# A change to a kernel

A Trainium2 kernel in Tile for eight cores. Each change is traced through the code before it is run; then its result is given, and at the end why.

## The inputs

From the reference program:

~~~python
kernel_name = 'mk_adaln_d1_jaxref_r4_de4731'
~~~

The reference program's inputs, by name, type and shape, before any split over the cores:

~~~text
L0_attn_x: bfloat16 [4, 1024, 512]
L0_attn_qn_g: bfloat16 [512]
L0_attn_qn_b: bfloat16 [512]
L0_attn_kvn_g: bfloat16 [512]
L0_attn_kvn_b: bfloat16 [512]
L0_attn_Wq: bfloat16 [512, 512]
L0_attn_bq: bfloat16 [512]
L0_attn_Wkv: bfloat16 [512, 1024]
L0_attn_bkv: bfloat16 [1024]
L0_attn_Wo: bfloat16 [512, 512]
L0_attn_bo: bfloat16 [512]
L0_attn_ln_g: bfloat16 [32]
L0_attn_ln_b: bfloat16 [32]
L0_ffn_w_gate: bfloat16 [2048, 512]
L0_ffn_w_up: bfloat16 [2048, 512]
L0_ffn_w_down: bfloat16 [512, 2048]
L0_c: bfloat16 [4, 512]
L0_wmod: bfloat16 [512, 3072]
~~~

## The kernel

This version passes the check below.

~~~python
from contextlib import ExitStack
import numpy as np
import ml_dtypes
import concourse.bass as bass
from concourse import mybir
from concourse.libnrt import (
    TRN2_NUM_CORES_PER_NODE,
    PhysicalAddress,
    get_dma_mask_from_physical,
    logical_to_physical_core_id,
)
from concourse.kernels.custom_comms.operand import DstId, remote_transfer
BF = mybir.dt.bfloat16
F32 = mybir.dt.float32
I32 = mybir.dt.int32
ALU = mybir.AluOpType
AF = mybir.ActivationFunctionType
ET = mybir.EngineType
ALL = [list(range(8))]
NODE = TRN2_NUM_CORES_PER_NODE
SHIFT = 36.0
SCALE = 32.0 ** -0.5
def input_shard_spec():
    b = ("core_a", "core_b")
    e = ("core_a", "core_b", "hbm")
    return {
        "L0_attn_x": (b, None, None),
        "L0_ffn_w_gate": (e, None),
        "L0_ffn_w_up": (e, None),
        "L0_ffn_w_down": (None, e),
    }
def _tables():
    bf = ml_dtypes.bfloat16
    f = np.float32
    ident = np.eye(128, dtype=f)
    blk = np.kron(np.eye(4, dtype=f), np.ones((32, 32), f))
    cen = ident - blk / 32.0
    rot = np.zeros((128, 128), f)
    for i in range(64):
        rot[2 * i, 2 * i + 1] = -1.0
        rot[2 * i + 1, 2 * i] = 1.0
    cr = cen @ rot
    sel = np.kron(np.eye(4, dtype=f), np.ones((32, 1), f))
    selb = np.zeros((128, 512), f)
    for h in range(64):
        selb[h, 32 * (h % 16):32 * (h % 16) + 32] = 1.0
    consts = np.concatenate([ident, cen.T, cr.T, sel, selb], axis=1).astype(bf)
    freq = (np.arange(0, 32, 2, dtype=f) / f(32)) * np.log(f(30000.0)).astype(f)
    trig, mask = [], []
    for p in range(2):
        pos = (2 * np.arange(512) + p).astype(f)
        ang = (pos[:, None] * freq[None, :]).astype(f).astype(np.float64)
        ang = np.tile(np.repeat(ang, 2, axis=1), (1, 4)).T
        k = np.arange(128)[:, None]
        q = np.arange(128)[None, :]
        own = (k <= q).astype(f)
        oth = (k <= q).astype(f) if p == 1 else (k < q).astype(f)
        trig.append(np.concatenate([np.cos(ang), np.sin(ang)], axis=1))
        mask.append(np.concatenate([own, oth], axis=1))
    core = np.zeros((8, 4, 132), f)
    for r in range(8):
        core[r, r // 2, 0:128] = 1.0
        core[r, :, 128] = 0.25 if r in (0, 1, 6, 7) else 0.0
        core[r, :, 129] = 1.0 if r in (4, 5) else 0.0
    return consts, np.concatenate(trig, axis=0).astype(f), np.concatenate(mask, axis=0).astype(bf), core.reshape(32, 132)
def _phys(arm, rank):
    me = arm.logical
    return logical_to_physical_core_id(me - me % 8 + rank, arm.node_id_4, trn_type="TRN2")
def _send(cc, arm, rank, sem, src, dst):
    pd = _phys(arm, rank)
    mask = get_dma_mask_from_physical(arm.pa.phys, pd)
    pa = PhysicalAddress.from_phys(pd)
    cc.remote_dma_fused([remote_transfer(
        dst_ids=[DstId(rid=pa.rid, pnc=pa.pnc)], dma_engine_mask=mask,
        remote_sem=sem.sem, src=src, dst=dst)])
def _nmask(arm, src_rank, dst_rank):
    return bin(get_dma_mask_from_physical(_phys(arm, src_rank), _phys(arm, dst_rank))).count("1")
def kernel(tc, ins, outs):
    nc = tc.nc
    I = {k[3:]: v[:] for k, v in ins.items()}
    PE, V, S, G, SY = nc.tensor, nc.vector, nc.scalar, nc.gpsimd, nc.sync
    consts_np, trig_np, mask_np, core_np = _tables()
    d_const = nc.inline_tensor(consts_np, name="tab_const")
    d_trig = nc.inline_tensor(trig_np, name="tab_trig")
    d_mask = nc.inline_tensor(mask_np, name="tab_mask")
    d_core = nc.inline_tensor(core_np, name="tab_core")
    pid = nc.sync.partition_id()
    par = pid % 2
    PSUM = bass.MemoryType.PSUM
    with ExitStack() as es:
        pool = es.enter_context(tc.sbuf_pool(name="sb", bufs=1))
        wk = es.enter_context(tc.sbuf_pool(name="wk", bufs=2))
        psa = es.enter_context(tc.tile_pool(name="psa", bufs=3, space=PSUM))
        psv = es.enter_context(tc.tile_pool(name="psv", bufs=1, space=PSUM))
        pss = es.enter_context(tc.tile_pool(name="pss", bufs=2, space=PSUM))
        def sb(name, shape, dt=BF):
            return pool.tile(shape, dt, name=name)
        def pA(shape=(128, 512), dt=F32):
            return psa.tile(list(shape), dt, name="pa", tag="pa")
        def pS(shape=(128, 2, 512), dt=F32):
            return pss.tile(list(shape), dt, name="ps", tag="ps")
        x_sb = sb("x_sb", [128, 4, 512])
        rows = sb("rows", [40, 128])
        cst = sb("cst", [128, 900])
        trig = sb("trig", [128, 2, 512], F32)
        mtab = sb("mtab", [128, 2, 128])
        wm = sb("wm", [128, 4, 1024])
        wms = sb("wms", [128, 4, 256])
        core = sb("core", [4, 132], F32)
        wq = sb("wq", [128, 4, 512])
        wkk = sb("wkk", [128, 4, 512])
        wv = sb("wv", [128, 4, 512])
        wo = sb("wo", [128, 4, 512])
        wgu = sb("wgu", [128, 2, 2, 512])
        wg, wu = wgu[:, 0], wgu[:, 1]
        wd = sb("wd", [128, 4, 256])
        brow = sb("brow", [1, 1024])
        mine = sb("mine", [128, 3072])
        ev = [sb(f"ev{i}", [128, 8, 1024]) for i in range(3)]
        KV = 4 * 256 + 2 * 528
        kv = [sb(f"kv{f}", [128, KV]) for f in range(2)]
        kvr = [sb(f"kvr{f}", [128, KV]) for f in range(2)]
        fl_s = sb("fl_s", [1, 16], F32)
        fl_r = sb("fl_r", [1, 8, 16], F32)
        mm_s = sb("mm_s", [4, 2, 256])
        mm_r = sb("mm_r", [4, 8, 2, 256])
        ys = nc.dram_tensor("ys_gather", [4, 4, 128, 2, 512], BF, kind="Internal")
        cc = es.enter_context(tc.collective(
            replica_groups=ALL, shared_outs=[*[e[:] for e in ev], *[k[:] for k in kvr], mm_r[:], fl_r[:], ys[:]], sems=12))
        with tc.manual_schedule(engines={ET.PE, ET.Activation, ET.DVE, ET.SP}):
            def v4(ap):
                return ap.rearrange("(k p) -> k p", p=128)
            G.dma_start(out=rows[0:16, :], in_=I["c"].rearrange("b (k p) -> (b k) p", p=128))
            SY.dma_start(out=cst[:], in_=d_const[:, :])
            SY.dma_start(out=x_sb[:], in_=I["attn_x"][0].rearrange("(j p two) d -> p j (two d)", j=4, two=2)[:, :, bass.ds(par * 512, 512)])
            wmv = I["wmod"].rearrange("(k p) n -> p k n", p=128)
            SY.dma_start(out=wm[:], in_=wmv[:, :, 0:1024])
            SY.dma_start(out=core[:], in_=d_core[bass.ds(pid * 4, 4), :])
            wkvv = I["attn_Wkv"].rearrange("(k p) n -> p k n", p=128)
            for i, n in enumerate(["attn_qn_g", "attn_qn_b", "attn_kvn_g", "attn_kvn_b", "attn_bq"]):
                G.dma_start(out=rows[16 + 4 * i:20 + 4 * i, :], in_=v4(I[n]))
            G.dma_start(out=rows[36:40, :], in_=v4(I["attn_bkv"][0:512]))
            lnrow = sb("lnrow", [2, 128])
            for i, n in enumerate(["attn_ln_g", "attn_ln_b"]):
                G.dma_start(out=lnrow[i:i + 1, :].rearrange("o (a d) -> o a d", a=4), in_=I[n].unsqueeze(0).unsqueeze(0).to_broadcast([1, 4, 32]))
            SY.dma_start(out=wg, in_=I["ffn_w_gate"].rearrange("(h p) d -> p h d", p=128))
            SY.dma_start(out=wu, in_=I["ffn_w_up"].rearrange("(h p) d -> p h d", p=128))
            SY.dma_start(out=wkk[:], in_=wkvv[:, :, 0:512])
            SY.dma_start(out=wd[:], in_=I["ffn_w_down"].rearrange("(k p) n -> p k n", p=128))
            SY.dma_start(out=wq[:], in_=I["attn_Wq"].rearrange("(k p) n -> p k n", p=128))
            SY.dma_start(out=trig[:], in_=d_trig[bass.ds(par * 128, 128), :].rearrange("p (c t) -> p c t", c=2))
            SY.dma_start(out=wv[:], in_=wkvv[:, :, 512:1024])
            SY.dma_start(out=wms[:], in_=wmv[:, :, bass.ds(pid * 256 + 1024, 256)])
            SY.dma_start(out=mtab[:], in_=d_mask[bass.ds(par * 128, 128), :].rearrange("p (c t) -> p c t", c=2))
            G.dma_start(out=brow[:, 0:512], in_=I["attn_bkv"][512:1024].unsqueeze(0))
            G.dma_start(out=brow[:, 512:1024], in_=I["attn_bo"].unsqueeze(0))
            SY.dma_start(out=wo[:], in_=I["attn_Wo"].rearrange("(k p) n -> p k n", p=128))
            ident = cst[:, 0:128]
            cenT = cst[:, 128:256]
            crT = cst[:, 256:384]
            sel = cst[:, 384:388]
            selb = cst[0:64, 388:900]
            ones_r = sb("ones_r", [1, 128])
            V.memset(ones_r[:], 1.0)
            for f in range(2):
                V.memset(kv[f][:, 1024:KV].rearrange("p (j h e) -> p j h e", j=2, h=16)[:, :, :, 32:33], 1.0)
            st1 = sb("st1", [128, 4, 2], F32)
            st2 = sb("st2", [128, 4, 2], F32)
            h_sb = sb("h_sb", [128, 4, 512])
            hnT = sb("hnT", [128, 4, 512])
            ca1 = sb("ca1", [128, 512])
            sa = sb("sa", [128, 512])
            c16 = sb("c16", [128, 16], F32)
            s_hi = sb("s_hi", [128, 4, 4])
            s_lo = sb("s_lo", [128, 4, 4])
            sbb = sb("sbb", [128, 4, 128])
            onehot = sb("onehot", [4, 128])
            nshift = sb("nshift", [128, 1], F32)
            V.memset(nshift[:], -SHIFT)
            ones_c = sb("ones_c", [128, 1], F32)
            V.memset(ones_c[:], 1.0)
            def stats(j, src, st):
                bs = wk.tile([128, 6], F32, name="bs")
                V.bn_stats(out=bs[:], in_=src[:, j, :])
                V.bn_aggr(out=st[:, j, :], in_=bs[:])
            def rsq_steps(v, y, t, it=2):
                V.tensor_scalar(out=t[:].bitcast(I32), in0=v.bitcast(I32), scalar1=1, scalar2=None, op0=ALU.logical_shift_right)
                yield
                V.tensor_scalar(out=y[:].bitcast(I32), in0=t[:].bitcast(I32), scalar1=-1.0, scalar2=float(0x5F3759DF), op0=ALU.mult, op1=ALU.add)
                yield
                for _ in range(it):
                    V.tensor_tensor(out=t[:], in0=y[:], in1=y[:], op=ALU.mult)
                    yield
                    V.scalar_tensor_tensor(out=t[:], in0=t[:], scalar=-0.5, in1=v, op0=ALU.mult, op1=ALU.mult)
                    yield
                    V.scalar_tensor_tensor(out=y[:], in0=t[:], scalar=1.5, in1=y[:], op0=ALU.add, op1=ALU.mult)
                    yield
            def run(*gens):
                gens = list(gens)
                while gens:
                    for g in list(gens):
                        try:
                            next(g)
                        except StopIteration:
                            gens.remove(g)
            def chain(*gens):
                for g in gens:
                    yield from g
            def rstd4(st, nm):
                v = wk.tile([128, 4], F32, name="rsv")
                y, t = sb("rs_y" + nm, [128, 4], F32), sb("rs_t" + nm, [128, 4], F32)
                V.tensor_scalar(out=v[:], in0=st[:, :, 1], scalar1=1e-5, scalar2=0.0, op0=ALU.add, op1=ALU.add)
                return y, rsq_steps(v[:], y, t)
            pc = pA((128, 16), BF)
            PE.transpose(pc[:], rows[0:16, :], ident[0:16, 0:16])
            pob = pA((128, 4), F32)
            ohc = sb("ohc", [128, 4], F32)
            for j in range(3):
                stats(j, x_sb, st1)
            V.tensor_copy(out=c16[:], in_=pc[:])
            th = sb("th", [128, 16], F32)
            S.activation(out=th[:], in_=c16[:], func=AF.Tanh, scale=0.5)
            V.tensor_copy(out=onehot[:], in_=core[:, 0:128])
            PE.matmul(pob[:], lhsT=onehot[:], rhs=ident[0:4, 0:4], start=True, stop=True)
            stats(3, x_sb, st1)
            sl = sb("sl", [128, 16], F32)
            sown = sb("sown", [128, 4, 4], F32)
            sown1 = sb("sown1", [128, 4], F32)
            shv = s_hi[:].rearrange("p k b -> p b k")
            def cchain():
                V.scalar_tensor_tensor(out=sl[:], in0=th[:], scalar=1.0, in1=c16[:], op0=ALU.add, op1=ALU.mult)
                yield
                V.tensor_copy(out=ohc[:], in_=pob[:])
                yield
                V.tensor_scalar(out=shv, in0=sl[:].rearrange("p (b k) -> p b k", b=4), scalar1=0.5, scalar2=0.0, op0=ALU.mult, op1=ALU.add)
                yield
                V.tensor_tensor(out=sown[:], in0=s_hi[:], in1=ohc[:].unsqueeze(1).to_broadcast([128, 4, 4]), op=ALU.mult)
                yield
                V.reduce_sum(out=sown1[:], in_=sown[:], axis=mybir.AxisListType.X)
                yield
                V.tensor_copy(out=sbb[:], in_=sown1[:].unsqueeze(2).to_broadcast([128, 4, 128]))
                yield
                V.scalar_tensor_tensor(out=s_lo[:].rearrange("p k b -> p b k"), in0=sl[:].rearrange("p (b k) -> p b k", b=4), scalar=0.5, in1=shv, op0=ALU.mult, op1=ALU.subtract)
            r1, g1 = rstd4(st1, "a")
            run(cchain(), g1)
            for m, dst in ((1, ca1), (0, sa)):
                p = pA()
                for k in range(4):
                    PE.matmul(p[:], lhsT=sbb[:, k, :], rhs=wm[:, k, 512 * m:512 * m + 512], start=k == 0, stop=k == 3)
                if m == 1:
                    S.add(out=dst[:], in_=p[:], add=1.0)
                else:
                    S.copy(out=dst[:], in_=p[:])
            for j in range(4):
                V.tensor_scalar(out=h_sb[:, j], in0=x_sb[:, j], scalar1=st1[:, j, 0:1], scalar2=r1[:, j:j + 1], op0=ALU.subtract, op1=ALU.mult)
            colt = sb("colt", [128, 26], F32)
            pc = pA((128, 48), BF)
            PE.transpose(pc[:, 0:40], rows[0:40, :], ident[0:40, 0:40])
            PE.transpose(pc[:, 40:42], lnrow[:], ident[0:2, 0:2])
            V.tensor_copy(out=colt[:], in_=pc[:, 16:42])
            qg, qb, kg, kb = (colt[:, 4 * i:4 * i + 4] for i in range(4))
            lng, lnb = colt[:, 24:25], colt[:, 25:26]
            qkb = sb("qkb", [128, 2, 4])
            V.tensor_copy(out=qkb[:, 0], in_=qb)
            V.tensor_copy(out=qkb[:, 1], in_=kb)
            for h in range(2):
                pt = pA((128, 1024), BF)
                for n, w in enumerate((wg, wu)):
                    for k in range(4):
                        PE.transpose(pt[:, n * 512 + k * 128:n * 512 + k * 128 + 128], w[:, h, 128 * k:128 * k + 128], ident)
                S.copy(out=mine[:, 1024 * h:1024 * h + 1024], in_=pt[:])
            for j in range(4):
                V.tensor_tensor(out=h_sb[:, j], in0=h_sb[:, j], in1=ca1[:], op=ALU.mult)
                V.tensor_tensor(out=h_sb[:, j], in0=h_sb[:, j], in1=sa[:], op=ALU.add)
                stats(j, h_sb, st2)
            waits = []
            pt = pA((128, 1024), BF)
            for h in range(2):
                for k in range(4):
                    PE.transpose(pt[:, h * 512 + k * 128:h * 512 + k * 128 + 128], wd[:, k, 128 * h:128 * h + 128], ident)
            S.mul(out=mine[:, 2048:3072], in_=pt[:], mul=0.5)
            for i in range(3):
                n = cc.remote_dma_broadcast_einops(ev[i][:], mine[:, 1024 * i:1024 * i + 1024], remote_sem=cc.sems[7 + i], repeat="R p f -> S p R f")
                waits.append((cc.sems[7 + i], n, ev[i][:]))
            pb = pA((128, 8), F32)
            bqk = sb("bqk", [128, 8], F32)
            for g in range(4):
                for k in range(4):
                    PE.matmul(pb[:, 4 + g:5 + g], lhsT=wkk[:, k, 128 * g:128 * g + 128], rhs=qkb[:, 1, k:k + 1], start=k == 0, stop=k == 3)
            for k in range(4):
                G.tensor_scalar(out=wkk[:, k], in0=wkk[:, k], scalar1=kg[:, k:k + 1], scalar2=0.0, op0=ALU.mult, op1=ALU.add)
            for g in range(4):
                for k in range(4):
                    PE.matmul(pb[:, g:g + 1], lhsT=wq[:, k, 128 * g:128 * g + 128], rhs=qkb[:, 0, k:k + 1], start=k == 0, stop=k == 3)
            for k in range(4):
                G.tensor_scalar(out=wq[:, k], in0=wq[:, k], scalar1=qg[:, k:k + 1], scalar2=0.0, op0=ALU.mult, op1=ALU.add)
            bv2 = sb("bv2", [1, 512])
            def v_prep():
                pv = pA((1, 512), F32)
                for k in range(4):
                    PE.matmul(pv[:], lhsT=qkb[:, 1, k:k + 1], rhs=wv[:, k, :], start=k == 0, stop=False)
                PE.matmul(pv[:], lhsT=ones_r[:, 0:1], rhs=brow[:, 0:512], start=False, stop=True)
                S.copy(out=bv2[:], in_=pv[:])
                for k in range(4):
                    G.tensor_scalar(out=wv[:, k], in0=wv[:, k], scalar1=kg[:, k:k + 1], scalar2=0.0, op0=ALU.mult, op1=ALU.add)
            v_prep()
            if True:
                pm = pA((4, 256), F32)
                for i in range(8):
                    PE.matmul(pm[:], lhsT=(s_hi if i < 4 else s_lo)[:, i % 4, :], rhs=wms[:, i % 4, :], start=i == 0, stop=i == 7)
                m0 = wk.tile([4, 256], F32, name="m0", bufs=1)
                m1 = wk.tile([4, 256], F32, name="m1", bufs=1)
                m2 = wk.tile([4, 256], F32, name="m2", bufs=1)
                S.copy(out=m0[:], in_=pm[:])
            r2, g2_ = rstd4(st2, "b")
            run(g2_)
            for j in range(4):
                hn = wk.tile([128, 512], BF, name="hn")
                V.tensor_scalar(out=hn[:], in0=h_sb[:, j], scalar1=st2[:, j, 0:1], scalar2=r2[:, j:j + 1], op0=ALU.subtract, op1=ALU.mult)
                pt = pA((128, 4, 128), BF)
                for k in range(4):
                    PE.transpose(pt[:, k, :], hn[:, 128 * k:128 * k + 128], ident)
                S.copy(out=hnT[:, :, 128 * j:128 * j + 128], in_=pt[:])
            V.tensor_tensor(out=bqk[:], in0=pb[:], in1=colt[:, 16:24], op=ALU.add)
            ep = sb("ep", [128, 4], F32)
            V.tensor_tensor(out=ep[:], in0=st2[:, :, 0], in1=st2[:, :, 0], op=ALU.mult)
            V.tensor_tensor(out=ep[:], in0=ep[:], in1=st2[:, :, 1], op=ALU.add)
            V.tensor_scalar(out=ep[:], in0=ep[:], scalar1=1e-20, scalar2=512.0 * SCALE / 1e-5, op0=ALU.max, op1=ALU.mult)
            V.reciprocal(out=ep[:], in_=ep[:])
            def mod_dve():
                V.tensor_scalar(out=m1[:], in0=m0[:], scalar1=0.0, scalar2=2.0, op0=ALU.is_ge, op1=ALU.mult)
                V.scalar_tensor_tensor(out=m2[:], in0=m0[:], scalar=-1.0, in1=m0[:], op0=ALU.mult, op1=ALU.max)
                V.tensor_scalar(out=m2[:], in0=m2[:], scalar1=core[:, 128:129], scalar2=0.0, op0=ALU.max, op1=ALU.add)
                V.tensor_scalar(out=m1[:], in0=m1[:], scalar1=-1.0, scalar2=0.0, op0=ALU.add, op1=ALU.add)
                V.tensor_tensor(out=m0[:], in0=m1[:], in1=m2[:], op=ALU.mult)
                V.tensor_scalar(out=m0[:], in0=m0[:], scalar1=core[:, 129:130], scalar2=0.0, op0=ALU.add, op1=ALU.add)
                V.tensor_copy(out=mm_s[:, 0], in_=m0[:])
                V.tensor_tensor(out=mm_s[:, 1], in0=m0[:], in1=mm_s[:, 0], op=ALU.subtract)
                n0 = cc.remote_dma_broadcast_einops(mm_r[:].rearrange("p r c n -> p r (c n)"), mm_s[:].rearrange("p c n -> p (c n)"), remote_sem=cc.sems[0], repeat="R p f -> S p R f")
                waits.append((cc.sems[0], n0, mm_r[:]))
                yield
            run(mod_dve())
            qT = sb("qT", [128, 4, 512])
            kTv = [kv[f][:, 0:1024].rearrange("p (g t) -> p g t", g=4) for f in range(2)]
            vAv = [kv[f][:, 1024:KV].rearrange("p (j h e) -> p j h e", j=2, h=16) for f in range(2)]
            kTr = [kvr[f][:, 0:1024].rearrange("p (g t) -> p g t", g=4) for f in range(2)]
            vAr = [kvr[f][:, 1024:KV].rearrange("p (j h e) -> p j h e", j=2, h=16) for f in range(2)]
            Q = {}
            def proj(w, f):
                wt, off = (wkk, 4) if w == "k" else (wq, 0)
                t0 = 256 * f
                t1 = wk.tile([128, 4, 256], BF, name="t1")
                t2 = wk.tile([128, 4, 256], BF, name="t2")
                tr = [trig[:, c, t0:t0 + 256].unsqueeze(1).to_broadcast([128, 2, 256]) for c in range(2)]
                for gp in range(2):
                    pa = pA((128, 2, 256))
                    A = wk.tile([128, 2, 256], F32, name="Aqk", bufs=3)
                    for g in (2 * gp, 2 * gp + 1):
                        for k in range(4):
                            PE.matmul(pa[:, g % 2], lhsT=wt[:, k, 128 * g:128 * g + 128], rhs=hnT[:, k, t0:t0 + 256], start=k == 0, stop=k == 3)
                    for g in (2 * gp, 2 * gp + 1):
                        S.activation(out=A[:, g % 2], in_=pa[:, g % 2], func=AF.Identity, bias=bqk[:, off + g:off + g + 1])
                    G.tensor_tensor(out=t2[:, 2 * gp:2 * gp + 2], in0=A[:], in1=tr[1], op=ALU.mult)
                    V.tensor_tensor(out=t1[:, 2 * gp:2 * gp + 2], in0=A[:], in1=tr[0], op=ALU.mult)
                Q[w, f] = (t1, t2)
                yield
            def rot(w, f):
                t1, t2 = Q[w, f]
                pr = pS((128, 4, 256))
                if f == 0:
                    rc = wk.tile([128, 4, 256], F32, name="rc" + w, bufs=1)
                elif w == "k":
                    rc = wgu[:].rearrange("p a b d -> p (a b d)").bitcast(F32).rearrange("p (g t) -> p g t", g=4)
                else:
                    rc = wkk[:].rearrange("p a d -> p (a d)").bitcast(F32).rearrange("p (g t) -> p g t", g=4)
                sq = wk.tile([128, 4, 256], BF, name="sq" + w, bufs=1)
                for gp in range(2):
                    PE.matmul(pr[:, 2 * gp:2 * gp + 2], lhsT=cenT, rhs=t1[:, 2 * gp:2 * gp + 2], start=True, stop=False)
                    PE.matmul(pr[:, 2 * gp:2 * gp + 2], lhsT=crT, rhs=t2[:, 2 * gp:2 * gp + 2], start=False, stop=True)
                S.activation(out=sq[:], in_=pr[:], func=AF.Square)
                S.copy(out=rc[:], in_=pr[:])
                Q[w, f] = (rc, sq)
                yield
            def var(f):
                pq = pA((128, 2, 2, 16))
                vv = wk.tile([128, 2, 2, 16], F32, name="vv", bufs=1)
                for i, w in enumerate("kq"):
                    rc, sq = Q[w, f]
                    for j in range(2):
                        for g in range(4):
                            PE.matmul(pq[:, j, i, 4 * g:4 * g + 4], lhsT=sq[:, g, 128 * j:128 * j + 128], rhs=sel, start=True, stop=True)
                V.scalar_tensor_tensor(out=vv[:].rearrange("p j w h -> p j (w h)"), in0=pq[:].rearrange("p j w h -> p j (w h)"), scalar=1.0 / 32.0,
                                       in1=ep[:, 2 * f:2 * f + 2].unsqueeze(2).to_broadcast([128, 2, 32]), op0=ALU.mult, op1=ALU.add)
                y = wk.tile([128, 2, 2, 16], F32, name="rs_yqk", bufs=1)
                t = wk.tile([128, 2, 2, 16], F32, name="rs_tqk", bufs=1)
                yield from (rsq_steps(vv[:].rearrange("p j w h -> p (j w h)"), y[:].rearrange("p j w h -> p (j w h)"), t[:].rearrange("p j w h -> p (j w h)")))
                rr = wk.tile([128, 2, 2, 2, 16], BF, name="rr", bufs=1)
                V.tensor_copy(out=rr[:, :, :, 0, :], in_=y[:])
                V.tensor_tensor(out=rr[:, :, :, 1, :], in0=y[:], in1=rr[:, :, :, 0, :], op=ALU.subtract)
                Q["rr", f] = rr
                yield
            def bct(f):
                rr = Q["rr", f]
                prr = pA((64, 2, 128), BF)
                for j in range(2):
                    PE.transpose(prr[:, j, :], rr[:, j].rearrange("p w c h -> p (w c h)"), ident)
                rrT = wk.tile([64, 256], BF, name="rrT", bufs=1)
                V.tensor_copy(out=rrT[:], in_=prr[:].rearrange("h j t -> h (j t)"))
                Q["rrT", f] = rrT
                yield
            def scale(w, f):
                rrT, rc = Q["rrT", f], Q[w, f][0]
                o = 0 if w == "k" else 32
                t0 = 256 * f
                for gp in range(2):
                    pg = pA((128, 2, 256))
                    for g2 in range(2):
                        g = 2 * gp + g2
                        PE.matmul(pg[:, g2], lhsT=selb[o:o + 32, 128 * g:128 * g + 128], rhs=rrT[o:o + 32, :], start=True, stop=True, tile_position=(o, 0))
                    if w == "k":
                        V.scalar_tensor_tensor(out=kTv[f][:, 2 * gp:2 * gp + 2, :], in0=pg[:], scalar=lng, in1=rc[:, 2 * gp:2 * gp + 2], op0=ALU.mult, op1=ALU.mult)
                    else:
                        q_ = wk.tile([128, 2, 256], F32, name="Aqk", bufs=3)
                        V.scalar_tensor_tensor(out=q_[:], in0=pg[:], scalar=lng, in1=rc[:, 2 * gp:2 * gp + 2], op0=ALU.mult, op1=ALU.mult)
                        V.tensor_scalar(out=qT[:, 2 * gp:2 * gp + 2, t0:t0 + 256], in0=q_[:], scalar1=lnb, scalar2=0.0, op0=ALU.add, op1=ALU.add)
                    yield
            def v_gen(f):
                for j in range(2):
                    pa = pA()
                    for k in range(4):
                        PE.matmul(pa[:], lhsT=hnT[:, k, 256 * f + 128 * j:256 * f + 128 * j + 128], rhs=wv[:, k, :], start=k == 0, stop=False)
                    PE.matmul(pa[:], lhsT=ones_r[:], rhs=bv2[:], start=False, stop=True)
                    S.copy(out=vAv[f][:, j, :, 0:32], in_=pa[:].rearrange("p (h e) -> p h e", h=16))
                    yield
            def exchange(f):
                for arm in tc.SwitchCoreId([ET.Pool], n=NODE):
                    r = arm.logical % 8
                    _send(cc, arm, r ^ 1, cc.sems[1 + f], kv[f][:], kvr[f][:])
                    cc.wait_inc(cc.sems[1 + f], _nmask(arm, r ^ 1, r), acquire=[kvr[f][:]])
                yield
            ga = sb("ga", [128, 512], F32)
            gb = sb("gb", [128, 512], F32)
            cbsb = sb("cbsb", [128, 8], F32)
            x2 = sb("x2", [128, 4, 512], F32)
            def mod_rest():
                for s0, dst in ((0, ga), (6, gb)):
                    p = pA()
                    for c in range(2):
                        PE.matmul(p[:], lhsT=onehot[:], rhs=mm_r[:, s0:s0 + 2, c, :], start=c == 0, stop=c == 1)
                    S.copy(out=dst[:], in_=p[:])
                pc = pA((128, 8))
                for i in range(8):
                    s0 = (4 if i < 4 else 2) + (i % 4) // 2
                    for c in range(2):
                        PE.matmul(pc[:, i:i + 1], lhsT=mm_r[:, s0, c, 128 * (i % 2):128 * (i % 2) + 128], rhs=onehot[:, 0:1], start=c == 0, stop=c == 1)
                V.tensor_copy(out=cbsb[:], in_=pc[:])
                yield
            lall = sb("lall", [128, 4, 2, 8], F32)
            h2T = h_sb
            def normalise(po, hh, atok, l):
                ao = wk.tile([128, 8, 33], F32, name="ao")
                V.tensor_copy(out=ao[:], in_=po[:])
                V.reciprocal(out=l, in_=ao[:, :, 32])
                V.tensor_tensor(out=atok[:, :, 2 * hh:2 * hh + 2, :].rearrange("p g r e -> p r g e"),
                                in0=ao[:, :, 0:32].rearrange("p (r g) e -> p r g e", r=2),
                                in1=l.rearrange("p (r g) -> p r g", r=2).unsqueeze(3).to_broadcast([128, 2, 4, 32]), op=ALU.mult)
            def out_proj(jq, atok):
                pt = pA((128, 4, 128), BF)
                for g in range(4):
                    PE.transpose(pt[:, g, :], atok[:, g].rearrange("p r e -> p (r e)"), ident)
                aT = wk.tile([128, 4, 128], BF, name="aT")
                V.tensor_copy(out=aT[:], in_=pt[:])
                yield
                yield
                pa = pA()
                for g in range(4):
                    PE.matmul(pa[:], lhsT=aT[:, g, :], rhs=wo[:, g, :], start=g == 0, stop=False)
                PE.matmul(pa[:], lhsT=ones_r[:], rhs=brow[:, 512:1024], start=False, stop=True)
                tf = wk.tile([128, 512], F32, name="Aqk", bufs=3)
                V.tensor_tensor(out=tf[:], in0=pa[:], in1=ga[:], op=ALU.mult)
                V.tensor_tensor(out=x2[:, jq], in0=tf[:], in1=x_sb[:, jq], op=ALU.add)
                yield jq
            def attn(jqs):
                units = [(jq, hh) for jq in jqs for hh in range(2)]
                state = {}
                todo = []
                def av(job):
                    jq, hh, n, n_kb, s, j, pt = job
                    if n == 0:
                        state["po"] = psv.tile([128, 8, 33], F32, name="po", tag="pv")
                    po = state["po"]
                    vt = (vAv, vAr)[s][j // 2]
                    for rr in range(2):
                        for g in range(4):
                            PE.matmul(po[:, rr * 4 + g, :], lhsT=pt[:, rr, g, :], rhs=vt[:, j % 2, 4 * g + 2 * hh + rr, :],
                                      start=n == 0 and rr == 0 and g == 0, stop=n == n_kb - 1 and rr == 1 and g == 3, skip_group_check=True)
                    if n == n_kb - 1:
                        if hh == 0:
                            state["atok"] = wk.tile([128, 4, 4, 32], BF, name="hn")
                        normalise(po, hh, state["atok"], lall[:, jq, hh, :])
                        if hh == 1:
                            state["out"] = out_proj(jq, state["atok"])
                def out_step():
                    if "out" in state:
                        try:
                            return next(state["out"])
                        except StopIteration:
                            del state["out"]
                for jq, hh in units:
                    kbs = [(s, j) for j in range(jq, -1, -1) for s in (0, 1)]
                    for n, (s, j) in enumerate(kbs):
                        kt = (kTv, kTr)[s][j // 2]
                        ps = pS()
                        for g in range(4):
                            for rr in range(2):
                                r = 2 * hh + rr
                                PE.matmul(ps[:, rr, 128 * g:128 * g + 128], lhsT=kt[32 * r:32 * r + 32, g, 128 * (j % 2):128 * (j % 2) + 128],
                                          rhs=qT[32 * r:32 * r + 32, g, 128 * jq:128 * jq + 128], start=True, stop=True, tile_position=(32 * r, 0))
                        pt = wk.tile([128, 2, 4, 128], BF, name="pt", bufs=6)
                        S.activation(out=pt[:].rearrange("p r g q -> p r (g q)"), in_=ps[:], func=AF.Exp, scale=SCALE, bias=nshift[:])
                        if j == jq:
                            pv_ = pt[:].rearrange("p r g q -> p (r g) q")
                            V.tensor_tensor(out=pv_, in0=pv_, in1=mtab[:, s, :].unsqueeze(1).to_broadcast([128, 8, 128]), op=ALU.mult)
                        todo.append((jq, hh, n, len(kbs), s, j, pt))
                        done = out_step()
                        if len(todo) > 3:
                            av(todo.pop(0))
                        yield done
                while todo:
                    done = out_step()
                    av(todo.pop(0))
                    yield done
                while "out" in state:
                    yield out_step()
            def ln2(f):
                st = wk.tile([128, 2, 2], F32, name="st3")
                for b in range(2):
                    bs = wk.tile([128, 6], F32, name="bs")
                    V.bn_stats(out=bs[:], in_=x2[:, 2 * f + b])
                    V.bn_aggr(out=st[:, b, :], in_=bs[:])
                    yield
                v = wk.tile([128, 2], F32, name="rsv2")
                r, t = wk.tile([128, 2], F32, name="rs_y2"), wk.tile([128, 2], F32, name="rs_t2")
                V.tensor_scalar(out=v[:], in0=st[:, :, 1], scalar1=1e-5, scalar2=0.0, op0=ALU.add, op1=ALU.add)
                for i, _ in enumerate(rsq_steps(v[:], r, t)):
                    if i % 4 == 3:
                        yield
                xhs = []
                for b in range(2):
                    xh = wk.tile([128, 512], BF, name="xh")
                    V.tensor_scalar(out=xh[:], in0=x2[:, 2 * f + b], scalar1=st[:, b, 0:1], scalar2=r[:, b:b + 1], op0=ALU.subtract, op1=ALU.mult)
                    xhs.append(xh)
                yield
                yield
                pt = pA((128, 4, 256), BF)
                for b in range(2):
                    for g in range(4):
                        PE.transpose(pt[:, g, 128 * b:128 * b + 128], xhs[b][:, 128 * g:128 * g + 128], ident)
                for g in range(4):
                    if g % 2:
                        V.tensor_scalar(out=h2T[:, g, 256 * f:256 * f + 256], in0=pt[:, g, :], scalar1=cbsb[:, g:g + 1], scalar2=cbsb[:, 4 + g:5 + g], op0=ALU.mult, op1=ALU.add)
                    else:
                        S.activation(out=h2T[:, g, 256 * f:256 * f + 256], in_=pt[:, g, :], func=AF.Identity, scale=cbsb[:, g:g + 1], bias=cbsb[:, 4 + g:5 + g])
                yield
            ov = outs[0][:].rearrange("b (j t) d -> j b (t d)", j=4)
            oi = outs[0][0].rearrange("(j p two) d -> j two p d", j=4, two=2)
            def send_y(jt, sem):
                for arm in tc.SwitchCoreId([ET.Pool, ET.SP], n=NODE):
                    r = arm.logical % 8
                    if r:
                        _send(cc, arm, 0, cc.sems[sem], hnT[:, jt], ys[jt, r // 2, :, r % 2, :])
                    else:
                        cc.wait_inc(cc.sems[sem], sum(_nmask(arm, q, 0) for q in range(1, 8)), acquire=[ys[jt]])
                        SY.dma_start(out=oi[jt, 0], in_=hnT[:, jt])
                        SY.dma_start(out=oi[jt, 1], in_=ys[jt, 0, :, 1, :])
                        SY.dma_start(out=ov[jt, 1:4], in_=ys[jt, 1:4].rearrange("b p two d -> b (p two d)"))
            gTv = wm[:].rearrange("p k (a t) -> p (k a) t", t=256)
            def ffn(f, wide, send=True):
                t0 = 256 * f
                w = 2 if wide else 1
                for u in range(0, 16, w):
                    if wide:
                        pp = pS()
                    else:
                        pp = pA((128, 2, 256))
                    for q in range(2):
                        if q:
                            yield
                        for i in range(w):
                            h, R = (u + i) // 8, (u + i) % 8
                            for k in range(4):
                                c0 = 512 * q + 128 * k
                                PE.matmul(pp[:, q, 256 * i:256 * i + 256], lhsT=ev[h][:, R, c0:c0 + 128], rhs=h2T[:, k, t0:t0 + 256], start=k == 0, stop=k == 3)
                    tt = wk.tile([128, 256 * w], BF, name="tt")
                    S.activation(out=tt[:], in_=pp[:, 0, :], func=AF.Tanh, scale=0.5)
                    V.scalar_tensor_tensor(out=tt[:], in0=tt[:], scalar=1.0, in1=pp[:, 0, :], op0=ALU.add, op1=ALU.mult)
                    V.tensor_tensor(out=gTv[:, u:u + w, :].rearrange("p h t -> p (h t)"), in0=tt[:], in1=pp[:, 1, :], op=ALU.mult)
                    yield
                for b in range(2):
                    jt = 2 * f + b
                    pa = pA()
                    for i in range(16):
                        h, R = i // 8, i % 8
                        PE.matmul(pa[:], lhsT=gTv[:, i, 128 * b:128 * b + 128], rhs=ev[2][:, R, 512 * h:512 * h + 512], start=i == 0, stop=i == 15)
                        if i % 4 == 3 and i < 15:
                            yield
                    tf = wk.tile([128, 512], F32, name="Aqk", bufs=3)
                    V.tensor_tensor(out=tf[:], in0=pa[:], in1=gb[:], op=ALU.mult)
                    V.tensor_tensor(out=hnT[:, jt], in0=tf[:], in1=x2[:, jt], op=ALU.add)
                    if send:
                        send_y(jt, 3 + jt)
                    yield
            def weave(a, b, na, nb):
                live = [True, True]
                while any(live):
                    for i, (g, n) in enumerate(((a, na), (b, nb))):
                        for _ in range(n):
                            if live[i]:
                                try:
                                    next(g)
                                except StopIteration:
                                    live[i] = False
            def some(g, n):
                for _ in range(n):
                    try:
                        next(g)
                    except StopIteration:
                        return
                    yield
            def until(g, jq):
                for v in g:
                    yield
                    if v == jq:
                        return
            run(chain(proj("k", 0), proj("q", 0), rot("k", 0), proj("k", 1), rot("q", 0), proj("q", 1)))
            for sem, n, ap in reversed(waits):
                cc.wait_inc(sem, n, acquire=[ap])
            run(var(0), chain(rot("k", 1), v_gen(0)))
            run(mod_rest())
            run(chain(bct(0), scale("k", 0)))
            run(exchange(0))
            run(chain(rot("q", 1), scale("q", 0)))
            run(var(1), v_gen(1))
            run(chain(bct(1), scale("k", 1)))
            run(exchange(1))
            att = attn((0, 1, 2, 3))
            ffa = ffn(0, False)
            weave(until(att, 1), scale("q", 1), 2, 1)
            weave(ln2(0), some(att, 6), 1, 1)
            weave(some(att, 6), some(ffa, 12), 1, 2)
            weave(att, some(ffa, 20), 1, 1)
            weave(ln2(1), ffa, 1, 1)
            run(ffn(1, True))
~~~

## The check

Each version is built for the chip and then run in the instruction-level simulator with its race detector on. The run must end, and the outputs must be finite and agree with the reference within bounds. A version can fail by a data race, a semaphore race, a deadlock, NaN or inf, wrong values, a read of memory that it has not written, or a refusal by the build. The simulator fills memory that was never written with NaN and refuses most reads of bytes that still belong to an earlier tile. Tile gives a tile its slot at its first write; tiles of one tag take their slots in the order in which the code first writes them, while other ready work may be reordered; a deadlock over slots is found when the kernel is built.

## Change 1, to the kernel above

~~~diff
--- before.py
+++ after.py
@@ -19,6 +19,7 @@
 ALL = [list(range(8))]
 NODE = TRN2_NUM_CORES_PER_NODE
 SHIFT = 36.0
+GOOD = 8 * 8192 - 0.5
 SCALE = 32.0 ** -0.5
 def input_shard_spec():
     b = ("core_a", "core_b")
@@ -125,8 +126,9 @@
         mm_s = sb("mm_s", [4, 2, 256])
         mm_r = sb("mm_r", [4, 8, 2, 256])
         ys = nc.dram_tensor("ys_gather", [4, 4, 128, 2, 512], BF, kind="Internal")
+        ys2 = nc.dram_tensor("ys_again", [4, 4, 128, 2, 512], BF, kind="Internal")
         cc = es.enter_context(tc.collective(
-            replica_groups=ALL, shared_outs=[*[e[:] for e in ev], *[k[:] for k in kvr], mm_r[:], fl_r[:], ys[:]], sems=12))
+            replica_groups=ALL, shared_outs=[*[e[:] for e in ev], *[k[:] for k in kvr], mm_r[:], fl_r[:], ys[:], ys2[:]], sems=12))
         with tc.manual_schedule(engines={ET.PE, ET.Activation, ET.DVE, ET.SP}):
             def v4(ap):
                 return ap.rearrange("(k p) -> k p", p=128)
@@ -179,6 +181,8 @@
             V.memset(nshift[:], -SHIFT)
             ones_c = sb("ones_c", [128, 1], F32)
             V.memset(ones_c[:], 1.0)
+            ones_cb = sb("ones_cb", [128, 1])
+            V.memset(ones_cb[:], 1.0)
             def stats(j, src, st):
                 bs = wk.tile([128, 6], F32, name="bs")
                 V.bn_stats(out=bs[:], in_=src[:, j, :])
@@ -308,8 +312,8 @@
                 pm = pA((4, 256), F32)
                 for i in range(8):
                     PE.matmul(pm[:], lhsT=(s_hi if i < 4 else s_lo)[:, i % 4, :], rhs=wms[:, i % 4, :], start=i == 0, stop=i == 7)
-                m0 = wk.tile([4, 256], F32, name="m0", bufs=1)
-                m1 = wk.tile([4, 256], F32, name="m1", bufs=1)
+                m0 = wk.tile([4, 256], F32, name="xh")
+                m1 = wk.tile([4, 256], F32, name="xh")
                 m2 = wk.tile([4, 256], F32, name="m2", bufs=1)
                 S.copy(out=m0[:], in_=pm[:])
             r2, g2_ = rstd4(st2, "b")
@@ -564,6 +568,10 @@
                 yield
             ov = outs[0][:].rearrange("b (j t) d -> j b (t d)", j=4)
             oi = outs[0][0].rearrange("(j p two) d -> j two p d", j=4, two=2)
+            def store(jt, y):
+                SY.dma_start(out=oi[jt, 0], in_=hnT[:, jt])
+                SY.dma_start(out=oi[jt, 1], in_=y[jt, 0, :, 1, :])
+                SY.dma_start(out=ov[jt, 1:4], in_=y[jt, 1:4].rearrange("b p two d -> b (p two d)"))
             def send_y(jt, sem):
                 for arm in tc.SwitchCoreId([ET.Pool, ET.SP], n=NODE):
                     r = arm.logical % 8
@@ -571,9 +579,7 @@
                         _send(cc, arm, 0, cc.sems[sem], hnT[:, jt], ys[jt, r // 2, :, r % 2, :])
                     else:
                         cc.wait_inc(cc.sems[sem], sum(_nmask(arm, q, 0) for q in range(1, 8)), acquire=[ys[jt]])
-                        SY.dma_start(out=oi[jt, 0], in_=hnT[:, jt])
-                        SY.dma_start(out=oi[jt, 1], in_=ys[jt, 0, :, 1, :])
-                        SY.dma_start(out=ov[jt, 1:4], in_=ys[jt, 1:4].rearrange("b p two d -> b (p two d)"))
+                        store(jt, ys)
             gTv = wm[:].rearrange("p k (a t) -> p (k a) t", t=256)
             def ffn(f, wide, send=True):
                 t0 = 256 * f
@@ -650,4 +656,75 @@
             weave(some(att, 6), some(ffa, 12), 1, 2)
             weave(att, some(ffa, 20), 1, 1)
             weave(ln2(1), ffa, 1, 1)
-            run(ffn(1, True))
+            ffb = ffn(1, True)
+            run(some(ffb, 4))
+            okm = wk.tile([128, 64], BF, name="okm", bufs=1)
+            lf = lall[:].rearrange("p j h r -> p (j h r)")
+            V.tensor_scalar(out=okm[:], in0=lf, scalar1=1e-34, scalar2=1.0, op0=ALU.is_ge, op1=ALU.mult)
+            V.scalar_tensor_tensor(out=okm[:], in0=lf, scalar=1e30, in1=okm[:], op0=ALU.is_le, op1=ALU.mult)
+            pf = psv.tile([1, 64], F32, name="pf", tag="pv")
+            PE.matmul(pf[:], lhsT=ones_cb[:], rhs=okm[:], start=True, stop=True)
+            V.reduce_sum(out=fl_s[:, 0:1], in_=pf[:], axis=mybir.AxisListType.X)
+            nf = cc.remote_dma_broadcast_einops(fl_r[:], fl_s[:], remote_sem=cc.sems[10], repeat="R p f -> S p R f")
+            cc.wait_inc(cc.sems[10], nf, acquire=[fl_r[:]])
+            run(some(ffb, 8))
+            ftot = wk.tile([1, 1], F32, name="ftot", bufs=1)
+            fbad = wk.tile([1, 1], I32, name="fbad", bufs=1)
+            V.reduce_sum(out=ftot[:], in_=fl_r[:, :, 0], axis=mybir.AxisListType.X)
+            V.tensor_scalar(out=fbad[:], in0=ftot[:], scalar1=GOOD, scalar2=1.0, op0=ALU.is_lt, op1=ALU.mult)
+            run(ffb)
+            bad = nc.values_load(fbad[0:1, 0:1], min_val=0, max_val=1)
+            with tc.If(bad != 0):
+                mT = wk.tile([128, 2, 128], F32, name="Aqk", bufs=3)
+                mneg = wk.tile([128, 2, 128], F32, name="Aqk", bufs=3)
+                pm = pA((128, 2, 128), BF)
+                for c in range(2):
+                    PE.transpose(pm[:, c, :], mtab[:, c, :], ident)
+                V.tensor_copy(out=mT[:], in_=pm[:])
+                V.tensor_scalar(out=mneg[:], in0=mT[:], scalar1=1e30, scalar2=-1e30, op0=ALU.mult, op1=ALU.add)
+                for jq in range(4):
+                    kbs = [(c, j) for j in range(jq + 1) for c in (0, 1)]
+                    w = 128 * len(kbs)
+                    atok = wk.tile([128, 4, 4, 32], BF, name="hn")
+                    for hh in range(2):
+                        po = psv.tile([128, 8, 33], F32, name="po", tag="pv")
+                        for i in range(8):
+                            rr, g = i // 4, i % 4
+                            r = 2 * hh + rr
+                            ps = pS((128, 1024))
+                            for n, (c, j) in enumerate(kbs):
+                                kt = (kTv, kTr)[c][j // 2]
+                                PE.matmul(ps[:, 128 * n:128 * n + 128], lhsT=qT[32 * r:32 * r + 32, g, 128 * jq:128 * jq + 128],
+                                          rhs=kt[32 * r:32 * r + 32, g, 128 * (j % 2):128 * (j % 2) + 128], start=True, stop=True, tile_position=(32 * r, 0))
+                            ss = wk.tile([128, 1024], F32, name="rck", bufs=1)
+                            V.tensor_copy(out=ss[:, 0:w], in_=ps[:, 0:w])
+                            dg = ss[:, w - 256:w].rearrange("p (c t) -> p c t", c=2)
+                            V.tensor_tensor(out=dg, in0=dg, in1=mT[:], op=ALU.mult)
+                            V.tensor_tensor(out=dg, in0=dg, in1=mneg[:], op=ALU.add)
+                            mx = wk.tile([128, 1], F32, name="mx")
+                            V.reduce_max(out=mx[:], in_=ss[:, 0:w], axis=mybir.AxisListType.X)
+                            V.tensor_scalar(out=mx[:], in0=mx[:], scalar1=-SCALE, scalar2=0.0, op0=ALU.mult, op1=ALU.add)
+                            pp = wk.tile([128, 1024], BF, name="pt", bufs=6)
+                            S.activation(out=pp[:, 0:w], in_=ss[:, 0:w], func=AF.Exp, scale=SCALE, bias=mx[:])
+                            pt_ = pA((128, 8, 128), BF)
+                            for n in range(len(kbs)):
+                                PE.transpose(pt_[:, n, :], pp[:, 128 * n:128 * n + 128], ident)
+                            pT = wk.tile([128, 8, 128], BF, name="pt", bufs=6)
+                            V.tensor_copy(out=pT[:, 0:len(kbs)], in_=pt_[:, 0:len(kbs)])
+                            for n, (c, j) in enumerate(kbs):
+                                PE.matmul(po[:, i, :], lhsT=pT[:, n, :], rhs=(vAv, vAr)[c][j // 2][:, j % 2, 4 * g + r, :],
+                                          start=i == 0 and n == 0, stop=i == 7 and n == len(kbs) - 1, skip_group_check=True)
+                        normalise(po, hh, atok, lall[:, jq, hh, :])
+                    run(out_proj(jq, atok))
+                for f in range(2):
+                    run(ln2(f))
+                    run(ffn(f, True, send=False))
+                for arm in tc.SwitchCoreId([ET.Pool, ET.SP], n=NODE):
+                    r = arm.logical % 8
+                    if r:
+                        for jt in range(4):
+                            _send(cc, arm, 0, cc.sems[11], hnT[:, jt], ys2[jt, r // 2, :, r % 2, :])
+                    else:
+                        cc.wait_inc(cc.sems[11], 4 * sum(_nmask(arm, q, 0) for q in range(1, 8)), acquire=[ys2[:]])
+                        for jt in range(4):
+                            store(jt, ys2)
~~~

### Trace

1. The diff, hunk by hunk.
   - Hunk 1 adds `GOOD = 8 * 8192 - 0.5`.
   - Hunk 2 adds DRAM `ys2` and puts it in `shared_outs`.
   - Hunk 3 adds `ones_cb`, [128,1] bf16, set to 1.0.
   - Hunk 4 moves `m0` and `m1` to the `wk` tag `xh`.
   - Hunks 5 and 6 factor the output DMAs into `store(jt, y)`.
   - Hunk 7 splits the last `ffn` run and adds `okm`, `pf` (tag `pv`), `ftot`, `fbad`, uses of `fl_s`, `fl_r` and sems 10 and 11, `values_load`, and an `If` with an exact-softmax fallback on tags `Aqk`, `pa`, `ps`, `pv`, `rck`, `pt`, `hn`, `mx`.

2. `GOOD` is 65535.5, which needs 17 bits and is exact in fp32. One core contributes 128 partitions x 64 columns = 8192 and eight cores 65536, an integer that fp32 also holds. A clean run gives `ftot` 65536, `is_lt` false and `fbad` 0. One bad entry gives 65535, which is below `GOOD`. The threshold is right.

3. Tag `xh`. `m0` is [4,256] fp32, 1024 bytes per partition; `xh` in `ln2` is [128,512] bf16, also 1024 bytes. The two slots go to `m0` (first write `S.copy(out=m0[:]...`), then `m1` (first write in `mod_dve`), then the four `xh` tiles. Could `xh` wait on a slot that is never released? The last readers of `m0` and `m1` lie in `mod_dve`, at the latest `V.tensor_tensor(out=mm_s[:, 1], in0=m0[:]...`, which needs nothing from `ln2`. No cycle.

4. SBUF growth. Two 1024-byte slots leave with the old `m0` and `m1` tags. The additions are `ones_cb`, `okm` (128 bytes), `ftot`, `fbad` and two small `mx` slots, together well under 1 KiB even with padding. `ss` under `rck` is 4096 bytes, as `rc` is; `pp` and `pT` under `pt` are 2048 bytes, as before; `mT` and `mneg` under `Aqk` are 1024 against 2048. The total falls. PSUM tags keep their sizes: 3 + 1 + 4 banks = 8.

5. `store` issues the same three DMAs in the same order, with `ys` as `y`. `ov` and `oi` are defined above it. No change of behaviour for `send_y`.

6. The flag computation. `lf` reads all of `lall`, [128,64]. `normalise` writes `lall[:, jq, hh, :]` for jq 0..3 and hh 0..1, 8 columns each: 8 x 8 = 64. The weave that drains `att` has finished before this line, so every column is written. The first instruction makes `okm` 1 where 1/l >= 1e-34; the second multiplies by (1/l <= 1e30). With scores shifted by 36 and q, k normalised, ordinary 1/l lies inside those limits. `okm` holds only 0 or 1, exact in bf16.

7. `pf` matmul: `ones_cb` [128,1] bf16 stationary and `okm` [128,64] bf16 moving give an output of [1,64] fp32 in one bank. The `pv` slot has one buffer; its earlier `po` is last read by `ao`'s copy in `normalise`, all earlier work. Each `pf` column is at most 128, and `V.reduce_sum(out=fl_s[:, 0:1], in_=pf[:]...)` gives 8192 in fp32. VectorE may read PSUM. This part closes.

8. The broadcast. `fl_s = sb("fl_s", [1, 16], F32)`. Who writes its sixteen columns? In the base kernel nobody writes `fl_s`; the memsets there are on `ones_r`, the `kv` ones columns, `nshift` and `ones_c`. The diff adds a memset of `ones_cb` and the one write `fl_s[:, 0:1]`, 4 bytes of 64. The send is `cc.remote_dma_broadcast_einops(fl_r[:], fl_s[:], ...)`, whose source is all of `fl_s[:]`: columns 1 to 15, 60 bytes on partition 0, have no writer anywhere. Pool `sb` has one buffer and this name is used once, so no earlier tile's data lies there under this name. The simulator holds NaN in those bytes, and the DMA reads them on every core on every schedule.

9. Does a narrower consumer close it? `V.reduce_sum(out=ftot[:], in_=fl_r[:, :, 0]...)` takes only column 0 of each rank, so the NaN never reaches `ftot`, `fbad` or an output. The value is harmless, yet the DMA read itself is of unwritten memory, which the check names as a failure. Whether a plain copy of such bytes is refused at the DMA is the remaining doubt; the printed lines show the read without condition.

10. Semaphores. `sems=12` gives indices 0..11; 0, 1, 2, 3..6 and 7..9 were taken, so 10 and 11 are fresh. Sem 10 has one broadcast and one wait of `nf`. The wait sits on each core after its own send; each send depends only on local attention, so no core's flag waits on another's flag. Core 0's waits on sems 3 and 4 for `ys` come earlier in code, but the other ranks' sends there precede their own sem 10 waits. No cycle.

11. The `If`. `fbad` is the same on every core, since each sums the same eight numbers, so no core alone enters. In the clean case the body is skipped at run time, but it must build. `ps` takes 128-column pieces, at most 8, each inside one 2 KiB bank; the `tile_position` row 32r matches the operands' start partitions. The transposes into `pt_` fill 8 x 128 bf16 = 2 KiB. `mT` and `mneg` hold two of three `Aqk` slots through jq 3, leaving one for `tf` in `out_proj`, which its own add to `x2` frees. `pp` and `pT` rotate over six `pt` slots. `ss` has one slot, freed by the Exp of the same trip.

12. `po` in the fallback: `start` only at i 0, n 0. The Trainium skill's PSUM page states that `first_mm` clears the bits of the whole bank over the quadrants written, so the later heads' first matmuls overwrite and then accumulate on disjoint columns. Head index i = 4*rr + g equals the layout `normalise` expects. Sem 11 gets four sends per rank, and the wait is four times the mask sum. Nothing here fails before step 8.

13. Weighing. The slot moves, space, threshold, semaphores and fallback shapes close. The one open fault is certain on every schedule: the remote DMA reads `fl_s[:]` after only `fl_s[:, 0:1]` was written. The forecast is a stop on a read of memory never written; the chance of a pass rests on the copy of fifteen unused words going unnoticed.

Verdict before the run: it reads memory that it has not written, or goes out of bounds (chance of passing: 33 in 100).

### Result

The version read memory that it had not written, or went out of bounds.

~~~text
concourse.bass_interp.WorkerFailure: Worker process crashed during simulation: 1 (exit code 1), 2 (exit code 1), 3 (exit code 1), 4 (exit code 1), 5 (exit code 1), 6 (exit code 1), 7 (exit code 1), 8 (exit code 1)
Worker 1 raised RuntimeError: Attempt to read data for sbuf tensor fl_s_134 (id: 29) accessed memory that's partially uninitialized
(The other workers' errors are in this exception's `raised`, and on stderr.)
~~~

## Trying a fix

Step 8 found this fault. The message's `fl_s_134` is `fl_s`, whose 16 columns got only `fl_s[:, 0:1]`; "partially uninitialized" is the other 15, which the broadcast reads on all eight workers. A repair must write them before the send; one early memset keeps source and destination shapes.

~~~diff
--- before.py
+++ after.py
@@ -184,4 +184,5 @@
             ones_cb = sb("ones_cb", [128, 1])
             V.memset(ones_cb[:], 1.0)
+            V.memset(fl_s[:], 0.0)
             def stats(j, src, st):
                 bs = wk.tile([128, 6], F32, name="bs")
~~~

All 64 bytes of `fl_s` are then written before the broadcast, and the later `reduce_sum` replaces column 0 on the same engine, an order Tile tracks. No tile, slot or semaphore count is added. The remaining risk is what the stop hid: the flag load, the `If` around collective sends, and the count on semaphore 11 when the body is skipped. The traced shapes and counts close, so a pass is more likely than not. Chance of passing: 77 in 100.

The patched version passed the check.

The run shows no read of unwritten memory on the paths that were run; it does not show whether any core entered the `If`, so the fallback stays unproven, and the patched version was not run on a chip. The patch cures the fault: every byte sent now has a writer. It gives up no part of the change, at the price of one small memset. The sentence above that a repair must write the columns is too strict: by the code, a send of only `fl_s[:, 0:1]` into column 0 of each rank in `fl_r` would not read them either. That version was not run.

## Why change 1 failed

The rule comes from the check and the message: a `repeat=` broadcast's read of SBUF memory never written is refused, whether or not a value is used. Before the change nothing read `fl_s`, so its unwritten columns did no harm.

By the code, a chip would send whatever those 60 bytes held, into columns of `fl_r` that nothing reads, so only the checker objects (not run on a chip).

The trace in hindsight. Step 8 decided it, and the result settles the doubt of steps 9 and 13, whether a plain copy of such bytes is refused. Step 10 is false at "The wait sits on each core after its own send": here `cc.wait_inc` executes nothing itself and makes this core's later uses of `fl_r[:]` wait. It is also false at "each send depends only on local attention": the attention whose sums are flagged reads `kvr`, which the partner core sends; no flag depends on another flag, so its finding of no cycle stands. Step 3 is false at "the four `xh` tiles": the fallback runs `ln2` twice more, so the code writes eight; its finding of no cycle stands too. The patched version passed, so no second fault showed.

To carry over. When a change starts sending a tile, or reading it in any other way, compare the bytes its writers cover with the whole slice that is read, even if only one column of the result is used.
